# Vector engine schedule at the tail of the main loop: order of masking, normalising, splitting and residual work for the last tiles, with an added wait in the normalise step

A Trainium2 kernel in raw Bass, reviewed for correctness before it was run.

## The reference

~~~python
import numpy as np
import jax
import jax.numpy as jnp
def _softmax(x, axis=-1):
    return jax.nn.softmax(x, axis=axis)
def _gelu(x):
    return jax.nn.gelu(x, approximate=True)
def _silu(x):
    return jax.nn.silu(x)
def _sigmoid(x):
    return jax.nn.sigmoid(x)
def _layernorm(x, axis=-1, eps=1e-05):
    m = jnp.mean(x, axis=axis, keepdims=True)
    v = jnp.var(x, axis=axis, keepdims=True)
    return (x - m) / jnp.sqrt(v + eps)
def _scatter_add(tgt, idx, src, axis=0):
    return tgt.at[idx].add(src)
def _segment_sum(src, seg, n):
    return jax.ops.segment_sum(src, seg, n)
kernel_name = 'mk_xattn_seq_d1_seqx_r2_5eebc4'
def setup_inputs(seed: int=0):
    np.random.seed(seed)
    _w = jnp.asarray
    def _rec_inputs():
        import jax
        import jax.numpy as jnp
        _rk = jax.random.key(seed)
        x = -0.0009896 + 1 * jax.random.normal(jax.random.fold_in(_rk, 1), (2, 2048, 512), jnp.float32)
        _lenS = 2048 - jax.random.randint(jax.random.fold_in(_rk, 7), (2,), 0, max(1, 2048 // 4) + 1, jnp.int32)
        _lenS2 = 77 - jax.random.randint(jax.random.fold_in(_rk, 8), (2,), 0, max(1, 77 // 4) + 1, jnp.int32)
        _ctx_768P = jax.random.normal(jax.random.fold_in(_rk, 11), (2, 16, 384), jnp.float32)
        _ctx_768c = jax.random.dirichlet(jax.random.fold_in(_rk, 511), 0.3 * jnp.ones((16,), jnp.float32), (2, 77))
        _ctx_768t = jnp.einsum('bsk,bkd->bsd', _ctx_768c, _ctx_768P)
        _ctx_768t = _ctx_768t * jax.lax.rsqrt(jnp.mean(jnp.square(_ctx_768t)) + 1e-12) * 0.953939
        ctx_768 = 0.00095986 + 0.999812 * (_ctx_768t + 0.3 * jax.random.normal(jax.random.fold_in(_rk, 611), (2, 77, 384), jnp.float32))
        _validS = jnp.arange(2048)[None, :] < _lenS[:, None]
        _validS2 = jnp.arange(77)[None, :] < _lenS2[:, None]
        _causal = jnp.tril(jnp.ones((2048, 2048), dtype=bool))
        mask_BxS2_if1 = jnp.where(jnp.ones((2, 77), dtype=bool), 1, 0).astype(jnp.int32)
        return (x, ctx_768, mask_BxS2_if1)
    x, ctx_768, mask_BxS2_if1 = _rec_inputs()
    def _L0_xattn_setup():
        import jax, jax.numpy as jnp
        import numpy as np
        import math
        H = 8
        D = 512
        D_I = 512
        D_L = 384
        EPS = 1e-05
        key = jax.random.key(seed)
        ks = jax.random.split(key, 8)
        B, NQ, NK = (8, 196, 128)
        img_embed = jax.random.normal(ks[0], (B, NQ, D_I), dtype=jnp.float32)
        sent_embed = jax.random.normal(ks[1], (B, NK, D_L), dtype=jnp.float32)
        atten_mask = jnp.ones((B, NK), dtype=jnp.int32)
        Wq = jax.random.normal(ks[2], (D_I, H * D), dtype=jnp.float32) * (1.0 / math.sqrt(D_I))
        Wk = jax.random.normal(ks[3], (D_L, H * D), dtype=jnp.float32) * (1.0 / math.sqrt(D_L))
        Wv = jax.random.normal(ks[4], (D_L, H * D), dtype=jnp.float32) * (1.0 / math.sqrt(D_L))
        Wo = jax.random.normal(ks[5], (H * D, D_I), dtype=jnp.float32) * (1.0 / math.sqrt(H * D))
        gamma = jnp.ones((D_I,), dtype=jnp.float32)
        beta = jnp.zeros((D_I,), dtype=jnp.float32)
        return {'img_embed': img_embed, 'sent_embed': sent_embed, 'atten_mask': atten_mask, 'Wq': Wq, 'Wk': Wk, 'Wv': Wv, 'Wo': Wo, 'gamma': gamma, 'beta': beta}
    _L0_xattn_all = _L0_xattn_setup()
    _L0_xattn_in = {k: v for k, v in _L0_xattn_all.items() if k in ('Wq', 'Wk', 'Wv', 'Wo', 'gamma', 'beta')}
    del _L0_xattn_all
    return {'x': x, 'ctx_768': ctx_768, 'mask_BxS2_if1': mask_BxS2_if1, 'L0_xattn_Wq': _L0_xattn_in['Wq'], 'L0_xattn_Wk': _L0_xattn_in['Wk'], 'L0_xattn_Wv': _L0_xattn_in['Wv'], 'L0_xattn_Wo': _L0_xattn_in['Wo'], 'L0_xattn_gamma': _L0_xattn_in['gamma'], 'L0_xattn_beta': _L0_xattn_in['beta']}
def reference(x, ctx_768, mask_BxS2_if1, L0_xattn_Wq, L0_xattn_Wk, L0_xattn_Wv, L0_xattn_Wo, L0_xattn_gamma, L0_xattn_beta):
    import jax
    import jax.numpy as jnp
    def _L0_xattn_ref(img_embed, sent_embed, atten_mask, Wq, Wk, Wv, Wo, gamma, beta):
        import jax, jax.numpy as jnp
        import numpy as np
        import math
        H = 8
        D = 512
        D_I = 512
        D_L = 384
        EPS = 1e-05
        B = img_embed.shape[0]
        Q = (img_embed @ Wq).reshape(B, -1, H, D).transpose(0, 2, 1, 3)
        K = (sent_embed @ Wk).reshape(B, -1, H, D).transpose(0, 2, 1, 3)
        V = (sent_embed @ Wv).reshape(B, -1, H, D).transpose(0, 2, 1, 3)
        score = jnp.einsum('bhqd,bhkd->bhqk', Q, K) / math.sqrt(D)
        mask = (atten_mask != 0)[:, None, None, :]
        score = jnp.where(mask, score, -jnp.inf)
        attn = jax.nn.softmax(score, axis=-1)
        ctx = jnp.einsum('bhqk,bhkd->bqhd', attn, V).reshape(B, -1, H * D)
        out = ctx @ Wo + img_embed
        mu = jnp.mean(out, axis=-1, keepdims=True)
        var = jnp.var(out, axis=-1, keepdims=True)
        return (out - mu) * jax.lax.rsqrt(var + EPS) * gamma + beta
    x = _L0_xattn_ref(x, ctx_768, mask_BxS2_if1, L0_xattn_Wq, L0_xattn_Wk, L0_xattn_Wv, L0_xattn_Wo, L0_xattn_gamma, L0_xattn_beta)
    return x
_drawn_inputs = setup_inputs
def setup_inputs(seed=0):
    import zlib
    import numpy as np
    out = dict(_drawn_inputs(seed))
    spreads = {'L0_xattn_gamma': (1.0, 0.2), 'L0_xattn_beta': (0.0, 0.1)}
    factors = {}
    for name, (base, spread) in spreads.items():
        noise = np.random.default_rng([zlib.crc32(name.encode()), seed]).standard_normal(out[name].shape)
        drawn = base * np.exp(spread * noise) if base else spread * noise
        out[name] = jnp.asarray(drawn.astype(out[name].dtype))
    for name, factor in factors.items():
        out[name] = (out[name] * factor).astype(out[name].dtype)
    return out
~~~

## The kernel before

This version passed the check below.

~~~python
from contextlib import ExitStack
import concourse.bass as bass
from concourse import mybir
F32 = mybir.dt.float32
F32R = mybir.dt.float32r
I32 = mybir.dt.int32
ALU = mybir.AluOpType
ACT = mybir.ActivationFunctionType
AX_X = mybir.AxisListType.X
P = 128
EPS = 1e-5
DMA_INC = 16
HALF_LOWEST = -3.0e38
class Shapes:
    def __init__(self, x_tiles, ctx_t, w_proj, w_out, mask):
        self.tiles = x_tiles.shape[0]
        self.model_t = x_tiles.shape[2]
        self.model = self.model_t * P
        self.ctx_t = ctx_t.shape[1]
        self.toks = ctx_t.shape[2]
        self.batches, self.keys = mask.shape
        self.heads = w_proj.shape[0]
        self.dim = w_proj.shape[3]
        self.dim_t = self.dim // P
        self.row = self.heads * self.keys
        self.half = self.row // 2
        self.key_t = -(-self.row // P)
        self.per_batch = self.tiles // self.batches
        assert self.toks == self.batches * self.keys and self.half <= 512 and self.heads % 2 == 0
        assert 2 * self.toks <= 512 and self.model <= 512 and self.dim_t % 2 == 0 and self.model_t % 2 == 0
        assert self.batches == 2
    def key_rows(self, j):
        return min(P, self.row - j * P)
def transposes_after(s):
    plan, j = [], 0
    for h in range(s.heads + 1):
        ready = []
        while j < s.key_t and j * P + s.key_rows(j) <= s.keys * h:
            ready += [(j, b) for b in range(s.batches)]
            j += 1
        plan.append(ready)
    return plan
def build(nc, x_tiles, x_rows, ctx_t, wk, wq_t, wv, wo, mask, gamma, beta, out):
    s = Shapes(x_tiles, ctx_t, wk, wo, mask)
    T, H, USES = s.tiles, s.heads, 2 * s.heads
    W_RING, X_RING, XS_RING, OUT_RING = 3, 3, 3, 3
    CHUNK = 2
    CHUNKS = T // CHUNK
    WARM_UP = 8
    plan = transposes_after(s)
    groups = [g for part in plan for g in part]
    group_no = {g: n for n, g in enumerate(groups)}
    with ExitStack() as stack:
        def sb(name, shape, dt=F32):
            return stack.enter_context(nc.sbuf_tensor(name, shape, dt))
        def sem(name):
            return stack.enter_context(nc.semaphore(name))
        ctx_sb = sb("ctx_sb", [P, s.ctx_t, s.toks])
        identity = sb("identity", [P, P])
        gamma_sb = sb("gamma_sb", [P, s.model])
        beta_sb = sb("beta_sb", [P, s.model])
        mask_sb = sb("mask_sb", [P, s.toks], I32)
        mask_low = sb("mask_low", [P, s.toks])
        mask_bias = sb("mask_bias", [P, s.batches, s.row])
        minus_half = sb("minus_half", [P, 1])
        zeros = sb("zeros", [P, s.model], mybir.dt.bfloat16)
        w_proj_sb = [sb(f"w_proj{n}", [P, s.ctx_t, s.dim]) for n in range(W_RING)]
        w_out_sb = [sb(f"w_out{n}", [P, s.dim_t, s.model]) for n in range(W_RING)]
        kv_t = [sb(f"kv_t{n}", [P, s.dim_t, s.toks]) for n in range(2)]
        a_hi = sb("a_hi", [P, s.model_t, s.batches, s.row], F32R)
        a_lo = sb("a_lo", [P, s.model_t, s.batches, s.row], F32R)
        vw_hi = sb("vw_hi", [P, s.batches, s.key_t, s.model], F32R)
        vw_lo = sb("vw_lo", [P, s.batches, s.key_t, s.model], F32R)
        xt_in = [sb(f"xt_in{n}", [P, CHUNK, s.model]) for n in range(X_RING)]
        x_in = [sb(f"x_in{n}", [P, CHUNK, s.model]) for n in range(X_RING)]
        xt_hi = [sb(f"xt_hi{n}", [P, s.model_t, P], F32R) for n in range(XS_RING)]
        xt_lo = [sb(f"xt_lo{n}", [P, s.model_t, P], F32R) for n in range(XS_RING)]
        masked = [sb(f"masked{n}", [P, s.row]) for n in range(2)]
        prob = [sb(f"prob{n}", [P, s.row]) for n in range(2)]
        neg_max = [sb(f"neg_max{n}", [P, H]) for n in range(2)]
        sums = [sb(f"sums{n}", [P, H]) for n in range(2)]
        inv_sums = sb("inv_sums", [P, H])
        stats = sb("stats", [P, 6])
        mean_var = [sb(f"mean_var{n}", [P, 2]) for n in range(2)]
        var_eps = sb("var_eps", [P, 1])
        rstd = sb("rstd", [P, 1])
        with nc.sbuf_tensor("vw_t", [P, s.model_t, s.batches, s.row], F32) as vw_t:
            pass
        pt_hi = [sb(f"pt_hi{n}", [P, s.key_t, P], F32R) for n in range(2)]
        pt_lo = [sb(f"pt_lo{n}", [P, s.key_t, P], F32R) for n in range(2)]
        resid = sb("resid", [P, s.model])
        centred = [sb(f"centred{n}", [P, s.model]) for n in range(2)]
        out_sb = [sb(f"out_sb{n}", [P, s.model]) for n in range(OUT_RING)]
        pairs = [stack.enter_context(nc.psum_tensor(f"pair{n}", [P, 2, 512], F32)) for n in range(4)]
        ps_scores = pairs[1::-1]
        ps_pt = pairs[2]
        ps_out = pairs[3]
        ps_proj = pairs[0]
        ps_outp = pairs[2]
        ps_vw = pairs[3]
        ld_ctx, ld_small = sem("ld_ctx"), sem("ld_small")
        ld_first = [sem(f"ld_first{m}") for m in range(s.dim_t)]
        ld_w_proj = [sem(f"ld_w_proj{n}") for n in range(W_RING)]
        ld_w_out = [sem(f"ld_w_out{n}") for n in range(W_RING)]
        ld_xt = [sem(f"ld_xt{n}") for n in range(X_RING)]
        ld_x = [sem(f"ld_x{n}") for n in range(X_RING)]
        stored = [sem(f"stored{n}") for n in range(OUT_RING)]
        pe_proj, pe_outp, pe_vw = sem("pe_proj"), sem("pe_outp"), sem("pe_vw")
        pe_scores, pe_pt, pe_out = sem("pe_scores"), sem("pe_pt"), sem("pe_out")
        act_kv, act_a_hi, act_vw_hi = sem("act_kv"), sem("act_a_hi"), sem("act_vw_hi")
        act_xt_hi, act_exp, act_pt_hi = sem("act_xt_hi"), sem("act_exp"), sem("act_pt_hi")
        dve_mask = sem("dve_mask")
        dve_a_lo, dve_vw_t, dve_vw_lo = sem("dve_a_lo"), sem("dve_vw_t"), sem("dve_vw_lo")
        dve_masked, dve_max, dve_inv, dve_prob = sem("dve_masked"), sem("dve_max"), sem("dve_inv"), sem("dve_prob")
        dve_pt_lo, dve_resid, dve_stats, dve_mv = sem("dve_pt_lo"), sem("dve_resid"), sem("dve_stats"), sem("dve_mv")
        dve_centred, dve_zero, dve_last = sem("dve_centred"), sem("dve_zero"), sem("dve_last")
        pool_const, pool_xt_lo = sem("pool_const"), sem("pool_xt_lo")
        pool_ve, pool_rstd, pool_scaled, pool_out = sem("pool_ve"), sem("pool_rstd"), sem("pool_scaled"), sem("pool_out")
        def use(n, ring):
            return DMA_INC * (n // ring + 1)
        def slab(psum_pair, bank):
            return psum_pair[:, bank, 0:2 * s.toks]
        def by_batch(ap):
            return ap.rearrange("p (m b k) -> p m b k", m=2, b=s.batches)
        def head_cols(t, bank, h):
            return t[:, 2 * bank:2 * bank + 2, :, h * s.keys:(h + 1) * s.keys]
        block = stack.enter_context(nc.Block())
        @block.sync
        def _(sp):
            xt_v = x_tiles.rearrange("t p k q -> p t (k q)")
            x_v = x_rows.rearrange("(t p) n -> p t n", p=P)
            def load_xt(c):
                if c >= X_RING:
                    sp.wait_ge(act_xt_hi, CHUNK * (c - X_RING + 1))
                    sp.wait_ge(pool_xt_lo, CHUNK * (c - X_RING + 1))
                sp.dma_start(xt_in[c % X_RING][:, :, :], xt_v[:, CHUNK * c:CHUNK * (c + 1), :])\
                  .then_inc(ld_xt[c % X_RING], DMA_INC)
            def load_x(c):
                if c >= X_RING:
                    sp.wait_ge(dve_resid, CHUNK * (c - X_RING + 1))
                sp.dma_start(x_in[c % X_RING][:, :, :], x_v[:, CHUNK * c:CHUNK * (c + 1), :])\
                  .then_inc(ld_x[c % X_RING], DMA_INC)
            sp.dma_start(ctx_sb[:, :, :], ctx_t).then_inc(ld_ctx, DMA_INC)
            def load_w_proj(u):
                src = (wk, wv)[u // H][u % H]
                if u >= W_RING:
                    sp.wait_ge(pe_proj, 2 * (u - W_RING + 1))
                if u > 0:
                    sp.dma_start(w_proj_sb[u % W_RING][:, :, :], src).then_inc(ld_w_proj[u % W_RING], DMA_INC)
                    return
                for m in range(s.dim_t):
                    cols = slice(m * P, (m + 1) * P)
                    sp.dma_start(w_proj_sb[0][:, :, cols], src[:, :, cols]).then_inc(ld_first[m], DMA_INC)
            def load_w_out(u):
                src = (wq_t, wo)[u // H][u % H]
                if u >= W_RING:
                    sp.wait_ge(pe_outp, 2 * (u - W_RING + 1))
                sp.dma_start(w_out_sb[u % W_RING][:, :, :], src).then_inc(ld_w_out[u % W_RING], DMA_INC)
            load_w_proj(0)
            for u in range(USES):
                if u + 1 < USES:
                    load_w_proj(u + 1)
                load_w_out(u)
                if H // 2 <= u < H // 2 + X_RING:
                    load_xt(u - H // 2)
                    load_x(u - H // 2)
            for i in range(T + OUT_RING):
                if i % CHUNK == 0 and X_RING + i // CHUNK < CHUNKS:
                    load_xt(X_RING + i // CHUNK)
                if i % CHUNK == 0 and i >= 2 * CHUNK and X_RING <= i // CHUNK + 1 < CHUNKS:
                    load_x(i // CHUNK + 1)
                t = i - OUT_RING
                if t >= 0:
                    if t < T - 1:
                        sp.wait_ge(pool_out, t + 1)
                    else:
                        sp.wait_ge(dve_last, 1)
                    sp.dma_start(out[t * P:(t + 1) * P, :], out_sb[t % OUT_RING][:, :])\
                      .then_inc(stored[t % OUT_RING], DMA_INC)
            for n in range(OUT_RING):
                sp.wait_ge(stored[n], DMA_INC * len(range(n, T, OUT_RING)))
        @block.tensor
        def _(pe):
            def project(u):
                if u > 0:
                    pe.wait_ge(ld_w_proj[u % W_RING], use(u if u % W_RING else u - W_RING, W_RING))
                w = w_proj_sb[u % W_RING]
                for m in range(s.dim_t):
                    if u == 0:
                        pe.wait_ge(ld_first[m], DMA_INC)
                    bank, at = m // 2, (m % 2) * s.toks
                    if m % 2 == 0 and u > 0:
                        pe.wait_ge(act_kv, 2 * (u - 1) + bank + 1)
                    for k in range(s.ctx_t):
                        mm = pe.matmul(ps_proj[:, bank, at:at + s.toks], w[:, k, m * P:(m + 1) * P],
                                       ctx_sb[:, k, :], start=(k == 0), stop=(k == s.ctx_t - 1))
                    if m % 2:
                        mm.then_inc(pe_proj, 1)
            def out_product(u):
                pe.wait_ge(ld_w_out[u % W_RING], use(u, W_RING))
                pe.wait_ge(act_kv, 2 * (u + 1))
                w = w_out_sb[u % W_RING]
                for m in range(s.model_t):
                    bank, at = m // 2, (m % 2) * s.toks
                    if m % 2 == 0 and u > 0:
                        if u <= H:
                            pe.wait_ge(dve_a_lo, 2 * (u - 1) + bank + 1)
                        else:
                            pe.wait_ge(dve_vw_t, 2 * (u - 1 - H) + bank + 1)
                    for k in range(s.dim_t):
                        mm = pe.matmul(ps_outp[:, bank, at:at + s.toks], w[:, k, m * P:(m + 1) * P],
                                       kv_t[u % 2][:, k, :], start=(k == 0), stop=(k == s.dim_t - 1))
                    if m % 2:
                        mm.then_inc(pe_outp, 1)
            def transpose_vw(h):
                for j, b in plan[h]:
                    n, rows = group_no[j, b], s.key_rows(j)
                    pe.wait_ge(dve_vw_t, 2 * h)
                    if n >= 2:
                        pe.wait_ge(dve_vw_lo, n - 1)
                    for m in range(s.model_t):
                        mm = pe.transpose(ps_vw[0:rows, b, m * P:(m + 1) * P],
                                          vw_t[:, m, b, j * P:j * P + rows], identity[:, :])
                    mm.then_inc(pe_vw, 1)
            def scores(i):
                b = i // s.per_batch
                pe.wait_ge(act_xt_hi, i + 1)
                pe.wait_ge(pool_xt_lo, i + 1)
                if i >= 2:
                    pe.wait_ge(dve_masked, i - 1)
                hi, lo = xt_hi[i % XS_RING], xt_lo[i % XS_RING]
                passes = [(hi, a_hi), (hi, a_lo), (lo, a_hi)]
                for k in range(s.model_t):
                    for n, (xs, a) in enumerate(passes):
                        for half in range(2):
                            mm = pe.matmul(ps_scores[i % 2][:, half, 0:s.half], xs[:, k, :],
                                           a[:, k, b, half * s.half:(half + 1) * s.half],
                                           start=(k == 0 and n == 0),
                                           stop=(k == s.model_t - 1 and n == len(passes) - 1))
                mm.then_inc(pe_scores, 1)
            def transpose_prob(i):
                pe.wait_ge(dve_prob, i + 1)
                if i >= 1:
                    pe.wait_ge(dve_pt_lo, 2 * i)
                for j in range(s.key_t):
                    rows = s.key_rows(j)
                    mm = pe.transpose(ps_pt[0:rows, j // 4, (j % 4) * P:(j % 4 + 1) * P],
                                      prob[i % 2][:, j * P:j * P + rows], identity[:, :])
                mm.then_inc(pe_pt, 1)
            def out_rows(i):
                b = i // s.per_batch
                pe.wait_ge(dve_pt_lo, 2 * (i + 1))
                if i >= 2:
                    pe.wait_ge(dve_resid, i - 1)
                hi, lo = pt_hi[i % 2], pt_lo[i % 2]
                passes = [(hi, vw_hi), (hi, vw_lo), (lo, vw_hi)]
                for j in range(s.key_t):
                    rows = s.key_rows(j)
                    for n, (ps, v) in enumerate(passes):
                        mm = pe.matmul(ps_out[:, i % 2, 0:s.model], ps[0:rows, j, :], v[0:rows, b, j, :],
                                       start=(j == 0 and n == 0),
                                       stop=(j == s.key_t - 1 and n == len(passes) - 1))
                mm.then_inc(pe_out, 1)
            pe.wait_ge(dve_zero, 1)
            for _ in range(WARM_UP):
                pe.matmul(ps_vw[:, 0, 0:s.model], zeros[:, 0:P], zeros[:, :], start=True, stop=True)
            pe.wait_ge(ld_ctx, DMA_INC)
            project(0)
            for u in range(USES):
                if u + 1 < USES:
                    project(u + 1)
                if u == USES - 1:
                    pe.wait_ge(dve_a_lo, 2 * H)
                    scores(0)
                out_product(u)
                if u == H:
                    pe.wait_ge(pool_const, 2)
                if u >= H:
                    transpose_vw(u - H)
            scores(1)
            transpose_vw(H)
            pe.wait_ge(dve_vw_t, 2 * H)
            transpose_prob(0)
            for i in range(2, T - 1):
                scores(i)
                if i == 2:
                    pe.wait_ge(dve_vw_lo, len(groups))
                if i < T - 2:
                    out_rows(i - 2)
                    transpose_prob(i - 1)
            scores(T - 1)
            transpose_prob(T - 3)
            out_rows(T - 4)
            transpose_prob(T - 2)
            out_rows(T - 3)
            transpose_prob(T - 1)
            out_rows(T - 2)
            out_rows(T - 1)
        @block.scalar
        def _(act):
            act.dma_start(mask_sb[:, :], mask.rearrange("b k -> (b k)").partition_broadcast(P)).then_inc(ld_small, DMA_INC)
            act.dma_start(gamma_sb[:, :], gamma.partition_broadcast(P)).then_inc(ld_small, DMA_INC)
            act.dma_start(beta_sb[:, :], beta.partition_broadcast(P)).then_inc(ld_small, DMA_INC)
            def copy_kv(u):
                scale = float(s.dim) ** -0.5 if u < H else 1.0
                if u >= 2:
                    act.wait_ge(pe_outp, 2 * (u - 1))
                for bank in range(2):
                    act.wait_ge(pe_proj, 2 * u + bank + 1)
                    act.activation(kv_t[u % 2][:, 2 * bank:2 * bank + 2, :],
                                   slab(ps_proj, bank).rearrange("p (m k) -> p m k", m=2),
                                   ACT.Copy, scale=scale).then_inc(act_kv, 1)
            def split_a(u):
                for bank in range(2):
                    act.wait_ge(pe_outp, 2 * u + bank + 1)
                    act.activation(head_cols(a_hi, bank, u), by_batch(slab(ps_outp, bank)), ACT.Copy)\
                       .then_inc(act_a_hi, 1)
            def split_vw(h):
                for j, b in plan[h]:
                    rows = s.key_rows(j)
                    act.wait_ge(pe_vw, group_no[j, b] + 1)
                    act.activation(vw_hi[0:rows, b, j, :], ps_vw[0:rows, b, 0:s.model], ACT.Copy)\
                       .then_inc(act_vw_hi, 1)
            def split_xt(i):
                c = i // CHUNK
                act.wait_ge(ld_xt[c % X_RING], use(c, X_RING))
                if i >= XS_RING:
                    act.wait_ge(pe_scores, i - XS_RING + 1)
                act.activation(xt_hi[i % XS_RING][:, :, :],
                               xt_in[c % X_RING][:, i % CHUNK, :].rearrange("p (k q) -> p k q", q=P),
                               ACT.Copy).then_inc(act_xt_hi, 1)
            def exps(i):
                act.wait_ge(dve_max, i + 1)
                for h in range(H):
                    cols = slice(h * s.keys, (h + 1) * s.keys)
                    e = act.activation(prob[i % 2][:, cols], masked[i % 2][:, cols], ACT.Exp,
                                       bias=neg_max[i % 2][:, h:h + 1], accum_out=sums[i % 2][:, h:h + 1])
                e.then_inc(act_exp, 1)
            def split_pt(i):
                act.wait_ge(pe_pt, i + 1)
                if i >= 2:
                    act.wait_ge(pe_out, i - 1)
                full = s.row // P
                act.activation(pt_hi[i % 2][:, 0:full, :],
                               ps_pt[:, 0, :].rearrange("p (j q) -> p j q", q=P), ACT.Copy).then_inc(act_pt_hi, 1)
                act.activation(pt_hi[i % 2][0:s.row % P, full, :], ps_pt[0:s.row % P, 1, 0:P],
                               ACT.Copy).then_inc(act_pt_hi, 1)
            copy_kv(0)
            for u in range(USES):
                if u + 1 < USES:
                    copy_kv(u + 1)
                if u < H:
                    split_a(u)
                if u == USES - 1:
                    exps(0)
                if u >= H:
                    split_vw(u - H)
                if u == H:
                    split_xt(0)
                    split_xt(1)
                    split_xt(2)
            split_vw(H)
            split_xt(3)
            split_pt(0)
            exps(1)
            for i in range(2, T):
                if i + 2 < T:
                    split_xt(i + 2)
                exps(i)
                split_pt(i - 1)
            split_pt(T - 1)
        @block.vector
        def _(dve):
            dve.memset(zeros[:, :], 0.0).then_inc(dve_zero, 1)
            dve.wait_ge(ld_small, 3 * DMA_INC)
            dve.tensor_scalar(mask_low[:, :], mask_sb[:, :], 0.0, HALF_LOWEST, ALU.is_equal, ALU.mult)\
               .then_inc(dve_mask, 1)
            dve.wait_ge(dve_mask, 1)
            low = mask_low[:, :].rearrange("p (b k) -> p b k", b=s.batches).unsqueeze(2)\
                .to_broadcast([P, s.batches, H, s.keys])
            dve.tensor_tensor(mask_bias[:, :, :].rearrange("p b (h k) -> p b h k", h=H), low, low, ALU.add)\
               .then_inc(dve_mask, 1)
            def split_a(u):
                for bank in range(2):
                    dve.wait_ge(act_a_hi, 2 * u + bank + 1)
                    dve.tensor_tensor(head_cols(a_lo, bank, u), by_batch(slab(ps_outp, bank)),
                                      head_cols(a_hi, bank, u).bitcast(F32), ALU.subtract).then_inc(dve_a_lo, 1)
            def copy_vw_t(h):
                for bank in range(2):
                    dve.wait_ge(pe_outp, 2 * (H + h) + bank + 1)
                    dve.tensor_copy(head_cols(vw_t, bank, h), by_batch(slab(ps_outp, bank))).then_inc(dve_vw_t, 1)
            def split_vw(h):
                for j, b in plan[h]:
                    rows = s.key_rows(j)
                    dve.wait_ge(act_vw_hi, group_no[j, b] + 1)
                    dve.tensor_tensor(vw_lo[0:rows, b, j, :], ps_vw[0:rows, b, 0:s.model],
                                      vw_hi[0:rows, b, j, :].bitcast(F32), ALU.subtract).then_inc(dve_vw_lo, 1)
            def mask_and_max(i):
                b = i // s.per_batch
                dve.wait_ge(pe_scores, i + 1)
                if i >= 2:
                    dve.wait_ge(act_exp, i - 1)
                dve.tensor_tensor(masked[i % 2][:, :].rearrange("p (a k) -> p a k", a=2), ps_scores[i % 2][:, :, 0:s.half],
                                  mask_bias[:, b, :].rearrange("p (a k) -> p a k", a=2), ALU.add)\
                   .then_inc(dve_masked, 1)
                dve.wait_ge(dve_masked, i + 1)
                dve.tensor_reduce(neg_max[i % 2][:, :], masked[i % 2][:, :].rearrange("p (h k) -> p h k", h=H), AX_X,
                                  ALU.max, negate=True).then_inc(dve_max, 1)
            def normalise(i):
                dve.wait_ge(act_exp, i + 1)
                dve.reciprocal(inv_sums[:, :], sums[i % 2][:, :]).then_inc(dve_inv, 1)
                dve.wait_ge(dve_inv, i + 1)
                by_head = prob[i % 2][:, :].rearrange("p (h k) -> p h k", h=H)
                dve.tensor_tensor(by_head, by_head, inv_sums[:, :].unsqueeze(2).to_broadcast([P, H, s.keys]),
                                  ALU.mult).then_inc(dve_prob, 1)
            def split_pt(i):
                full = s.row // P
                dve.wait_ge(act_pt_hi, 2 * i + 1)
                dve.tensor_tensor(pt_lo[i % 2][:, 0:full, :], ps_pt[:, 0, :].rearrange("p (j q) -> p j q", q=P),
                                  pt_hi[i % 2][:, 0:full, :].bitcast(F32), ALU.subtract).then_inc(dve_pt_lo, 1)
                dve.wait_ge(act_pt_hi, 2 * i + 2)
                dve.tensor_tensor(pt_lo[i % 2][0:s.row % P, full, :], ps_pt[0:s.row % P, 1, 0:P],
                                  pt_hi[i % 2][0:s.row % P, full, :].bitcast(F32), ALU.subtract)\
                   .then_inc(dve_pt_lo, 1)
            def residual(i):
                c = i // CHUNK
                dve.wait_ge(pe_out, i + 1)
                dve.wait_ge(ld_x[c % X_RING], use(c, X_RING))
                dve.wait_ge(dve_centred, i)
                y = resid[:, :]
                dve.tensor_tensor(y, ps_out[:, i % 2, 0:s.model], x_in[c % X_RING][:, i % CHUNK, :], ALU.add)\
                   .then_inc(dve_resid, 1)
                dve.wait_ge(dve_resid, i + 1)
                dve.bn_stats(stats[:, :], y).then_inc(dve_stats, 1)
                dve.wait_ge(dve_stats, i + 1)
                if i >= 2:
                    dve.wait_ge(pool_out, i - 1)
                mv = mean_var[i % 2]
                dve.bn_aggr(mv[:, :], stats[:, :]).then_inc(dve_mv, 1)
                dve.wait_ge(dve_mv, i + 1)
                dve.scalar_tensor_tensor(out=centred[i % 2][:, :], in0=y, scalar=mv[:, 0:1], in1=gamma_sb[:, :],
                                         op0=ALU.subtract, op1=ALU.mult).then_inc(dve_centred, 1)
            for u in range(USES):
                if u < H:
                    split_a(u)
                else:
                    if u == USES - 1:
                        mask_and_max(0)
                    copy_vw_t(u - H)
                    if u == USES - 1:
                        normalise(0)
                    split_vw(u - H)
            mask_and_max(1)
            split_vw(H)
            split_pt(0)
            mask_and_max(2)
            normalise(1)
            split_pt(1)
            normalise(2)
            for i in range(3, T - 1):
                mask_and_max(i)
                residual(i - 3)
                normalise(i)
                split_pt(i - 1)
            mask_and_max(T - 1)
            residual(T - 4)
            normalise(T - 1)
            split_pt(T - 2)
            residual(T - 3)
            split_pt(T - 1)
            residual(T - 2)
            residual(T - 1)
            dve.wait_ge(pool_rstd, T)
            dve.wait_ge(dve_centred, T)
            last = (T - 1) % OUT_RING
            dve.wait_ge(stored[last], DMA_INC * ((T - 1) // OUT_RING))
            dve.scalar_tensor_tensor(out=out_sb[last][:, :], in0=centred[(T - 1) % 2][:, :], scalar=rstd[:, 0:1],
                                     in1=beta_sb[:, :], op0=ALU.mult, op1=ALU.add).then_inc(dve_last, 1)
        @block.gpsimd
        def _(pool):
            pool.memset(minus_half[:, :], -0.5)
            pool.memset(identity[:, :], 0.0).then_inc(pool_const, 1)
            pool.wait_ge(pool_const, 1)
            pool.affine_select(out=identity[:, :], in_=identity[:, :], compare_op=ALU.not_equal, fill=1.0, base=0,
                               pattern=[[-1, P]], channel_multiplier=1).then_inc(pool_const, 1)
            pool.wait_ge(pool_const, 2)
            def split_xt(i):
                c = i // CHUNK
                pool.wait_ge(act_xt_hi, i + 1)
                src = xt_in[c % X_RING][:, i % CHUNK, :].rearrange("p (k q) -> p k q", q=P)
                pool.tensor_tensor(xt_lo[i % XS_RING][:, :, :], src, xt_hi[i % XS_RING][:, :, :].bitcast(F32),
                                   ALU.subtract).then_inc(pool_xt_lo, 1)
            def scale_and_shift(i):
                c, o = centred[i % 2][:, :], out_sb[i % OUT_RING][:, :]
                pool.wait_ge(dve_mv, i + 1)
                pool.tensor_scalar(var_eps[:, :], mean_var[i % 2][:, 1:2], EPS, None, ALU.add).then_inc(pool_ve, 1)
                pool.wait_ge(pool_ve, i + 1)
                pool.tensor_tensor(rstd[:, :], var_eps[:, :], minus_half[:, :], ALU.pow).then_inc(pool_rstd, 1)
                if i == T - 1:
                    return
                pool.wait_ge(pool_rstd, i + 1)
                pool.wait_ge(dve_centred, i + 1)
                pool.tensor_scalar(c, c, rstd[:, 0:1], 1.0, ALU.mult, ALU.mult).then_inc(pool_scaled, 1)
                if i >= OUT_RING:
                    pool.wait_ge(stored[i % OUT_RING], DMA_INC * (i // OUT_RING))
                pool.wait_ge(pool_scaled, i + 1)
                pool.tensor_tensor(o, c, beta_sb[:, :], ALU.add).then_inc(pool_out, 1)
            pool.wait_ge(ld_small, 3 * DMA_INC)
            split_xt(0)
            split_xt(1)
            split_xt(2)
            for i in range(1, T + 3):
                if i + 2 < T:
                    split_xt(i + 2)
                if i >= 3:
                    scale_and_shift(i - 3)
def kernel(x, ctx_768, mask_BxS2_if1, L0_xattn_Wq, L0_xattn_Wk, L0_xattn_Wv, L0_xattn_Wo, L0_xattn_gamma,
           L0_xattn_beta):
    import numpy as np
    import concourse.bacc as bacc
    from concourse.bass_utils import run_bass_kernel_spmd
    batches, queries, model = x.shape
    _, keys, ctx_width = ctx_768.shape
    dim = 512
    heads = L0_xattn_Wk.shape[1] // dim
    x, ctx = np.asarray(x), np.asarray(ctx_768)
    def by_partition(w):
        w = np.asarray(w)
        return w.reshape(w.shape[0] // P, P, heads, dim).transpose(2, 1, 0, 3)
    def tall(w):
        w = np.asarray(w)
        return w.reshape(heads, dim // P, P, w.shape[1]).transpose(0, 2, 1, 3)
    arrays = {
        "x_tiles": x.reshape(batches * queries // P, P, model // P, P).transpose(0, 3, 2, 1),
        "x_rows": x.reshape(batches * queries, model),
        "ctx_t": ctx.reshape(batches * keys, ctx_width // P, P).transpose(2, 1, 0),
        "wk": by_partition(L0_xattn_Wk),
        "wq_t": tall(np.asarray(L0_xattn_Wq).T),
        "wv": by_partition(L0_xattn_Wv),
        "wo": tall(L0_xattn_Wo),
        "mask": np.asarray(mask_BxS2_if1),
        "gamma": np.asarray(L0_xattn_gamma),
        "beta": np.asarray(L0_xattn_beta),
    }
    arrays = {name: np.ascontiguousarray(a) for name, a in arrays.items()}
    nc = bacc.Bacc("TRN2", target_bir_lowering=False, num_devices=1)
    aps = {n: nc.dram_tensor(n, a.shape, mybir.dt.from_np(a.dtype), kind="ExternalInput").ap()
           for n, a in arrays.items()}
    out = nc.dram_tensor("out", (batches * queries, model), F32, kind="ExternalOutput").ap()
    build(nc, out=out, **aps)
    result = run_bass_kernel_spmd(nc, [arrays], core_ids=[0])
    return result.results[0]["out"].reshape(batches, queries, model)
~~~

## The change

The last few tiles are rescheduled on the Vector engine so that the other engines get their inputs sooner. Masking and max of the final tile move ahead of the normalise of the tile before it, which lets the Scalar engine start the last exponentials early. The residual work of tiles T-4 and T-3 moves behind the softmax and split steps that feed the Tensor engine's last transposes and `out_rows` calls. Normalise gains a wait on its own previous product, so that the single `inv_sums` buffer is not rewritten before that product has read it.

~~~diff
--- before.py
+++ after.py
@@ -407,8 +407,9 @@
                 dve.tensor_reduce(neg_max[i % 2][:, :], masked[i % 2][:, :].rearrange("p (h k) -> p h k", h=H), AX_X,
                                   ALU.max, negate=True).then_inc(dve_max, 1)
             def normalise(i):
                 dve.wait_ge(act_exp, i + 1)
+                dve.wait_ge(dve_prob, i)
                 dve.reciprocal(inv_sums[:, :], sums[i % 2][:, :]).then_inc(dve_inv, 1)
                 dve.wait_ge(dve_inv, i + 1)
                 by_head = prob[i % 2][:, :].rearrange("p (h k) -> p h k", h=H)
                 dve.tensor_tensor(by_head, by_head, inv_sums[:, :].unsqueeze(2).to_broadcast([P, H, s.keys]),
@@ -459,16 +460,17 @@
             normalise(2)
             for i in range(3, T - 1):
                 mask_and_max(i)
                 residual(i - 3)
+                if i == T - 2:
+                    mask_and_max(T - 1)
                 normalise(i)
                 split_pt(i - 1)
-            mask_and_max(T - 1)
-            residual(T - 4)
             normalise(T - 1)
             split_pt(T - 2)
+            residual(T - 4)
+            split_pt(T - 1)
             residual(T - 3)
-            split_pt(T - 1)
             residual(T - 2)
             residual(T - 1)
             dve.wait_ge(pool_rstd, T)
             dve.wait_ge(dve_centred, T)
~~~

## The check

The check is the build for the chip, then a run in the instruction-level simulator with its race detector on. The run must end, and the outputs must be finite and agree with the reference within bounds. The ways it can end:

A. it passes
B. a data race: two accesses to the same memory (SBUF, PSUM or DRAM) that nothing orders, a PSUM bank conflict among them
C. a semaphore race: a wait that different increments can meet, or an increment or clear that is not ordered with a wait and can change what the wait sees
D. deadlock or hang: instructions wait on each other for ever, whether the build finds the cycle, the simulator stops, or the run times out
E. NaN or inf turns up in an output or on the way
F. wrong values: finite, but they differ from the reference by more than the check allows
G. a read of memory that was never written or still holds another tile's data, or an access out of bounds
H. the build refuses the kernel: no space, an operand or instruction that the hardware rules do not allow, or a check of the builder such as low-precision accumulation
I. the chip stops the program with an error

## The review, before the run

Sizes: T = 32, H = 8, keys = 77, row = 616, key_t = 5. The new Vector order at the end, for `i == 30`, is mask(30), residual(27), mask(31), normalise(30), split_pt(29). After the loop come normalise(31), split_pt(30), residual(28), split_pt(31), residual(29), residual(30), residual(31). Every function still runs once per tile in rising order, so all semaphore totals are unchanged.

**Deadlock, mask(31) ahead of normalise(30).** This is the place that deserves the least trust.
- mask(31) waits for `pe_scores` 32. The PE order is transpose_prob(28), scores(30), scores(31), transpose_prob(29), because `if i < T - 2` drops the pair at i = 30.
- transpose_prob(28) needs `dve_prob` 29 and `dve_pt_lo` 56, both reached by the end of trip 29.
- scores(31) needs `dve_masked` 30, reached at mask(29), and `act_xt_hi` and `pool_xt_lo` 32. ACT issues split_xt(31) before exps(29), and Pool issues it before scale_and_shift(26).
- mask(31) also waits for `act_exp` 30, which is exps(29), and that needs only mask(29). No cycle.

**Deadlock, the rest of the tail.**
- split_pt(29) needs ACT's split after `pe_pt` 30. transpose_prob(29) needs `dve_prob` 30 and `dve_pt_lo` 58, both present.
- normalise(31) needs exps(31), which follows ACT's split_pt(29) and needs `dve_max` 32, both present.
- split_pt(30) needs `pe_pt` 31 and `pe_out` 29. out_rows(28) asks for `dve_resid` 27, and 28 exist. transpose_prob(30) needs `dve_prob` 31 and `dve_pt_lo` 60, both present.
- out_rows(29) needs `dve_resid` 28, which residual(27) supplies, so delaying residual(28) does not block it.
- split_pt(31) needs `pe_pt` 32 and `pe_out` 30, both reachable without residual(28).
- out_rows(30) needs `dve_resid` 29, and out_rows(31) needs 30 and `dve_pt_lo` 64. residual(28), split_pt(31) and residual(29) supply them before residuals 30 and 31 wait on `pe_out`.

**`inv_sums`, one buffer.** Between the product of normalise(30) and the reciprocal of normalise(31) there is now only split_pt(29), which waits on `act_pt_hi` and not on a Vector result. The Trainium skill's VectorE page says program order alone does not protect a same-engine read after a write; here a write follows a read, with nothing else between them to order the two. `dve.wait_ge(dve_prob, i)` closes this: 31 means products 0 to 30 are done. At i = 0 the wait is for 0, as `dve.wait_ge(dve_centred, i)` already does.

**Buffers with two slots.**
- `masked[1]` and `neg_max[1]`: mask(31) waits for exps(29) through `act_exp`.
- `sums[1]`: normalise(29) waited for its own `dve_inv` before mask(31) raised `dve_max`, so exps(31) comes after that read.
- `prob[1]`: exps(31) follows ACT's split_pt(29), which waited for `pe_pt` 30, so transpose_prob(29) has finished. The earlier `dve_max` does not bypass this.
- `pt_hi` and `pt_lo`: ACT's `act.wait_ge(pe_out, i - 1)` frees the slot, and the Vector split waits on ACT. This holds for 30 and 31.
- `resid`, `stats`, `mean_var`, `centred`: each residual still waits on `dve_centred` i and `pool_out` i - 1.

**PSUM.**
- Scores pair 0 is rewritten by scores(31) after mask(29) through `dve_masked` 30.
- `ps_pt` is rewritten only after `dve_pt_lo` 2i.
- `ps_out` bank 0 is read by residual(28) while out_rows(29) writes bank 1. out_rows(30) waits for `dve_resid` 29.

**Loads and stores.** load_x(15) needs `dve_resid` 26, reached in trip 28. The last store still follows `dve_last`, and its slot wait of 160 matches ten earlier stores.

**Semaphores and numerics.** `dve_prob` is raised by the Vector engine alone, so no wait can be met by a different increment. Shapes, layouts and arithmetic are unchanged.

Chances: A 94%, B 2.5%, C 0.5%, D 1.5%, E 0.3%, F 0.5%, G 0.3%, H 0.3%, I 0.1%.
Forecast: A

## The result

The version passed the check.

## An earlier try

An earlier version of this change failed with a data race:

~~~text
RaceCondition: Single-core race (core 0)
WRITE(inv_sums) without proper synchronization with prior op READ(inv_sums) which is DVE instruction #341, but this WRITE is only synchronized with DVE instructions through #340.
Prior Instruction I-3948 : DVE TensorTensor wait:S[dve_inv]>=31 out=[dt.float32@prob0_set:[[616, 128], [1, 616]]] in=[dt.float32@prob0_set:[[616, 128], [1, 616]], dt.float32@inv_sums_set:[[8, 128], [1, 8], [0, 77]]] op=AluOpType.mult  update:S[dve_prob]++1
Current Instruction I-3954 : DVE Reciprocal wait:S[act_exp]>=32 out=[dt.float32@inv_sums_set:[[8, 128], [1, 8]]] in=[dt.float32@sums1_set:[[8, 128], [1, 8]]]  update:S[dve_inv]++1
~~~

From that version to this one:

~~~diff
--- before.py
+++ after.py
@@ -408,6 +408,7 @@
                                   ALU.max, negate=True).then_inc(dve_max, 1)
             def normalise(i):
                 dve.wait_ge(act_exp, i + 1)
+                dve.wait_ge(dve_prob, i)
                 dve.reciprocal(inv_sums[:, :], sums[i % 2][:, :]).then_inc(dve_inv, 1)
                 dve.wait_ge(dve_inv, i + 1)
                 by_head = prob[i % 2][:, :].rearrange("p (h k) -> p h k", h=H)
~~~

## Which parts matter

Each of these was run through the same check:

- the change without its part at lines 411 to 411 (from `dve.reciprocal(inv_sums[:, :], sums[i % 2][:, :]).then_inc(dve_inv, 1)`) of the kernel before: failed with a data race ("RaceCondition: Single-core race (core 0) / WRITE(inv_sums) without proper synchronization with prior op READ(inv_sums) which is DVE instruction #341, but this WRITE is only synchronized with DVE instructions through #340. / Prior Instruction I-3948 : DVE TensorTensor wait:S[dve_inv]>=31 out=[dt.float32@prob0_set:[[616, 128], [1, 616]]] in=[dt.float32@prob0_set:[[616, 128], [1, 616]], dt.float32@inv_sums_set:[[8, 128], [1, 8], [0, 77]]] op=AluOpType.mult  update:S[dve_prob]++1")
- the change without its part at lines 463 to 470 (from `normalise(i)`) of the kernel before: passed the check

## Why

The change reorders the Vector engine's last trips and adds one wait. The runs divide it cleanly. The reorder without the wait failed with a data race on `inv_sums`, the wait without the reorder passed, and both together passed.

**`inv_sums`.** There is one buffer for all tiles. The product in `normalise(i)` reads it and the reciprocal in `normalise(i + 1)` overwrites it, both on the Vector engine. The detector did not count program order between the two as enough.

In the kernel before, `normalise` had no wait on its own earlier product. In the steady loop, `mask_and_max(i)` and `residual(i - 3)` stood between two calls. Each waits on a Vector operation issued after the older product, for example `dve.wait_ge(dve_masked, i + 1)`. The tool's wording, "only synchronized with DVE instructions through #340", suggests that such a wait covers every Vector instruction up to the one waited for.

At the old tail, `mask_and_max(T - 1)` and `residual(T - 4)` gave the same cover before `normalise(T - 1)`. The change moves one ahead of `normalise(30)` and the other behind `normalise(31)`. Only `split_pt(29)` is left between them. Its waits on `act_pt_hi` lead through `pe_pt` 30 to `dve_prob` 30, which is product 29, one short. The wait on `act_exp` 32 leads to `dve_max` 32, raised by `mask_and_max(31)`, which now comes before product 30.

The message agrees. The prior instruction waits for `dve_inv` 31, so it belongs to i = 30. The current one waits for `act_exp` 32, so it belongs to i = 31.

`dve.wait_ge(dve_prob, i)` asks for 31 before that reciprocal, so product 30 has finished. At i = 0 it asks for 0.

The start of the kernel has nearly the same shape without a race: `normalise(1)`, `split_pt(1)`, `normalise(2)`. There the split leads to `dve_prob` 2, which is product 1, the one that matters.

**Early masking.** In code order on the Vector engine `mask_and_max(31)` now stands before `normalise(30)`, and it waits for `pe_scores` 32. On the Tensor engine `scores(31)` stands before `transpose_prob(30)`, the operation that needs `normalise(30)`. So `scores(31)` asks for nothing that the waiter holds back. Slot 1 of `masked` and `neg_max` is free through `dve.wait_ge(act_exp, i - 1)`, which is 30.

**Late residuals.** `out_rows(29)` waits for `dve_resid` 28, which `residual(27)` supplies inside the loop. `transpose_prob(31)` stands before `out_rows(30)`, so `split_pt(31)` does not need `residual(28)`. Had `residual(27)` and `residual(28)` been placed after `split_pt(31)`, the Vector engine would wait in `split_pt(31)` for `transpose_prob(31)`. That stands behind `out_rows(29)`, which would wait for `residual(27)`. This would be a deadlock (not run).

**Slots.** `prob[1]` is rewritten by `exps(31)`, which follows the Scalar engine's `split_pt(29)` and its wait for `pe_pt` 30. The slots of `pt_hi` and `pt_lo` are freed by `act.wait_ge(pe_out, i - 1)`.

**Not settled.** No run took the tail moves one at a time. By the code, moving only one of the two covering calls would have left the other's wait in place (not run). No timing is shown, so whether the new order is faster is open.

## On a chip

Whether the unguarded order would give wrong values on a chip is not shown. The Trainium skill's VectorE page reports stale data measured for a same-engine read after a write, while this hazard is a write after a read. The page also warns of a trn2 deadlock under dense semaphore increments from several engines, and nothing shown says whether this kernel's density matters there.

## The review in hindsight

The forecast was right. The deciding step was the `inv_sums` paragraph: it saw that the move left only `split_pt(29)` between two uses of a single buffer, and that `dve.wait_ge(dve_prob, i)` with value 31 covers product 30. The earlier try and the run without that wait confirm it, down to the buffer and the pair of operations.

One reason there is loose. The review says `split_pt(29)` "waits on `act_pt_hi` and not on a Vector result". Followed back, `act_pt_hi` does rest on a Vector result: the Scalar split waits on `pe_pt`, and `transpose_prob(29)` waits on `dve_prob` 30. The point is that this reaches product 29 and not product 30. By the loose reasoning, `normalise(1)`, `split_pt(1)`, `normalise(2)` in the kernel before would look unsafe, yet that version passed.

The review also did not say why the old tail needed no wait, namely that the masking and residual calls carried it. The deadlock walk through the tail gave the right counts.

## What to carry to other kernels

When calls are moved, list the waits inside them that also protect some other single buffer, and check each pair of uses that loses its cover. Follow a cross-engine wait back to the exact trip it proves, since one trip short can be a race, as the run without the wait shows. A wait placed beside the buffer's own overwrite, for the count that its last reader raises, does not depend on which other waits stand between the two; check that nothing else raises that semaphore.
